# A change to a kernel

A Trainium2 kernel in Tile for eight cores. Each change is traced through the code before it is run; then its result is given, and at the end why.

## The inputs

From the reference program:

~~~python
kernel_name = 'mk_xattn_ffn_d1_seqx_r4_d8befa'
~~~

The reference program's inputs, by name, type and shape, before any split over the cores:

~~~text
x: bfloat16 [8, 256, 512]
ctx_2048: bfloat16 [8, 256, 512]
L0_xattn_time_decay: bfloat16 [512]
L0_xattn_time_first: bfloat16 [512]
L0_ffn_gate_w: bfloat16 [8, 512]
L0_ffn_w1: bfloat16 [8, 512, 2048]
L0_ffn_b1: bfloat16 [8, 2048]
L0_ffn_w2: bfloat16 [8, 2048, 512]
L0_ffn_b2: bfloat16 [8, 512]
~~~

## The kernel

This version passes the check below.

~~~python
import concourse.bass as bass
import concourse.tile as tile
from concourse import mybir
from concourse.masks import make_identity
from concourse.libnrt import get_dma_mask_from_physical, logical_to_physical_core_id, PhysicalAddress
F32 = mybir.dt.float32
BF16 = mybir.dt.bfloat16
F16 = mybir.dt.float16
U32 = mybir.dt.uint32
ACT = mybir.ActivationFunctionType
ALU = mybir.AluOpType
AX = mybir.AxisListType
EPS = 1e-5
UMAX = 75.0
SHIFT = 38.0
PRE = 3
W1_CHUNKS = [[(3, 2), (5, 3), (8, 4), (12, 4)], [(3, 5), (8, 4), (12, 4)]]
TINY = 1e-12
N_ENG = 8
PIECES = [(0, 0, 512), (1, 0, 256), (1, 256, 128), (1, 384, 128)]
AREAS = [(0, 0, 512, (0,)), (1, 0, 256, (1,)), (1, 256, 256, (2, 3))]
def input_shard_spec():
    m = ("core_a", "core_b", "hbm")
    return {"x": (m, None, None), "ctx_2048": (m, None, None)}
def _engines(mask, n):
    bits = [e for e in range(16) if mask >> e & 1][:n]
    assert len(bits) == n
    return sum(1 << e for e in bits)
class Pinned:
    def __init__(self, tc, eng):
        self.tc, self.eng = tc, eng
    def __getattr__(self, name):
        f = getattr(self.eng, name)
        return lambda *a, **k: self.tc.keep_in_program_order(f(*a, **k))
def kernel(tc, ins, outs):
    nc = tc.nc
    x, ctx = ins["x"], ins["ctx_2048"]
    td, tf = ins["L0_xattn_time_decay"], ins["L0_xattn_time_first"]
    gw, w1, b1 = ins["L0_ffn_gate_w"], ins["L0_ffn_w1"], ins["L0_ffn_b1"]
    w2, b2 = ins["L0_ffn_w2"], ins["L0_ffn_b2"]
    out = outs[0]
    with tc.sbuf_pool(name="sb", bufs=1) as sb, tc.sbuf_pool(name="wk", bufs=2) as wk:
        every = sb.tile([1, 8, 8], F32, name="every")
        gat = [sb.tile([128, 8, n], BF16, name=f"gat{i}") for i, (_, _, n, _) in enumerate(AREAS)]
        with tc.collective(
            replica_groups=[list(range(8))],
            shared_outs=[every[:], *[t[:] for t in gat]],
            sems=6,
        ) as cc:
            body(tc, nc, cc, sb, wk, every, gat, x, ctx, td, tf, gw, w1, b1, w2, b2, out)
def body(tc, nc, cc, sb, wk, every, gat, x, ctx, td, tf, gw, w1, b1, w2, b2, out):
    P = 128
    xt = sb.tile([P, 2, 512], BF16, name="xt")
    vt = sb.tile([P, 2, 512], BF16, name="vt")
    tdu = sb.tile([8, P], BF16, name="tdu")
    gwt = sb.tile([8, 512], BF16, name="gwt")
    b1t = sb.tile([P, P], BF16, name="b1t")
    pre = sb.tile([P, 8, 4, PRE * P], BF16, name="pre")
    xv = x[0].rearrange("(a p) c -> p a c", p=P)
    nc.sync.dma_start(out=xt[:, 0], in_=xv[:, 0])
    nc.scalar.dma_start(out=xt[:, 1], in_=xv[:, 1])
    nc.scalar.preload_act_table_set("natural_log_exp_and_others")
    nc.sync.dma_start(out=tdu[0:4, :], in_=td.rearrange("(g p) -> g p", p=P))
    nc.scalar.dma_start(out=tdu[4:8, :], in_=tf.rearrange("(g p) -> g p", p=P))
    nc.sync.dma_start(out=vt[:], in_=ctx[0].rearrange("(a p) c -> p a c", p=P))
    nc.sync.dma_start(out=gwt[:], in_=gw[:, :])
    nc.sync.dma_start(out=b1t[:], in_=b1.rearrange("e (f p) -> (e f) p", p=P))
    for e in range(8):
        nc.sync.dma_start(
            out=pre[:, e], in_=w1[e, :, 0 : PRE * P].rearrange("(kc p) f -> p kc f", p=P)
        )
    V, S, G_, T = (Pinned(tc, e) for e in (nc.vector, nc.scalar, nc.gpsimd, nc.tensor))
    idb = sb.tile([P, P], BF16, name="idb")
    make_identity(nc, idb[:])
    idh = sb.tile([P, P], F16, name="idh")
    V.tensor_copy(idh[:], idb[:])
    eps = sb.tile([P, 1], F32, name="eps")
    V.memset(eps[:], EPS)
    ones = sb.tile([P, P], BF16, name="ones")
    V.memset(ones[:], 1.0)
    h_tok = sb.tile([P, 2, 512], F32, name="h_tok")
    hnT = sb.tile([P, 4, 256], BF16, name="hnT")
    L = sb.tile([P, 2, 8], F32, name="L")
    b1T = sb.tile([P, P], F32, name="b1T")
    sel = sb.tile([1, 8], U32, name="sel")
    with tc.psum_pool(name="ps1", bufs=1) as ps1:
        AB = sb.tile([P, 4, 2, 257], BF16, name="AB")
        G_.memset(AB[:, :, 1, 0:1], TINY)
        st = sb.tile([P, 2, 6], F32, name="st")
        mv = sb.tile([P, 2, 2], F32, name="mv")
        rstd = sb.tile([P, 2], F32, name="rstd")
        xn = sb.tile([P, 2, 512], F16, name="xn")
        for a in range(2):
            V.bn_stats(st[:, a], xt[:, a])
        for a in range(2):
            V.bn_aggr(mv[:, a], st[:, a])
        xT = ps1.tile([P, 4, 256], BF16, name="xT", tag="xT")
        vT = ps1.tile([P, 4, 256], BF16, name="vT", tag="vT")
        xS = sb.tile([P, 4, 256], BF16, name="xS")
        vS = sb.tile([P, 4, 256], BF16, name="vS")
        tdT = ps1.tile([P, 8], BF16, name="tdT", tag="hL")
        for a in range(2):
            for g in range(4):
                T.transpose(xT[:, g, a * P : (a + 1) * P], xt[:, a, g * P : (g + 1) * P], idb[:])
        T.transpose(tdT[:], tdu[:], idb[0:8, 0:8])
        def v_in(g):
            for a in range(2):
                T.transpose(vT[:, g, a * P : (a + 1) * P], vt[:, a, g * P : (g + 1) * P], idb[:])
        for g in range(4):
            v_in(g)
        S.activation(rstd[:], mv[:, :, 1], ACT.Ln, bias=eps[:])
        S.activation(rstd[:], rstd[:], ACT.Exp, scale=-0.5)
        V.tensor_copy(xS[:, 0:2], xT[:, 0:2])
        par = sb.tile([P, 4], F32, name="par")
        V.tensor_scalar(par[:], tdT[:, 4:8], -UMAX, UMAX, ALU.max, ALU.min)
        V.tensor_copy(xS[:, 2:4], xT[:, 2:4])
        eu = sb.tile([P, 4], F32, name="eu")
        S.activation(eu[:], par[:], ACT.Exp)
        D = [sb.tile([P, P], BF16, name=f"D{g}") for g in range(4)]
        dec = sb.tile([P, 4], F32, name="dec")
        S.activation(dec[:], tdT[:, 0:4], ACT.Exp)
        S.activation(dec[:], dec[:], ACT.Exp, scale=-1.0)
        nmr = sb.tile([P, 1], F32, name="nmr")
        G_.tensor_scalar(nmr[:], mv[:, 1, 0:1], rstd[:, 1:2], -1.0, ALU.mult, ALU.mult)
        for a, g in ((0, 0), (1, 0), (0, 1)):
            c = slice(g * 256, g * 256 + 256)
            V.tensor_scalar(
                xn[:, a, c], xt[:, a, c], mv[:, a, 0:1], rstd[:, a : a + 1], ALU.subtract, ALU.mult
            )
        S.activation(
            xn[:, 1, 256:512], xt[:, 1, 256:512], ACT.Identity, bias=nmr[:], scale=rstd[:, 1:2]
        )
        for g in range(4):
            G_.tensor_scalar(D[g][:], idb[:], eu[:, g : g + 1], None, ALU.mult)
        ru = sb.tile([P, 4], F32, name="ru")
        V.tensor_scalar(ru[:], par[:], 0.0, None, ALU.max)
        for i in range(2):
            S.copy(vS[:, 2 * i : 2 * i + 2], vT[:, 2 * i : 2 * i + 2])
        kT, k_pair = [], []
        yT = sb.tile([P, 4, 256], BF16, name="yT")
        gT = sb.tile([P, 4, 16], BF16, name="gT")
        st2 = sb.tile([P, 2, 2, 6], F32, name="st2")
        M = sb.tile([P, 4], F32, name="M")
        bia = sb.tile([P, 4], F32, name="bia")
        F1 = sb.tile([P, 4, 256], BF16, name="F1")
        t1 = sb.tile([P, 4, 256], BF16, name="t1")
        nS = sb.tile([P, 3, 256], BF16, name="nS")
        r = sb.tile([P, 4, 256], BF16, name="r")
        lden = sb.tile([P, 4, 256], F32, name="lden")
        def early(n, tag):
            e = ps1.tile([P, 512], F32, name="early", tag=tag)
            for _ in range(n):
                T.matmul(e[:], idb[:], xt[:, 0], start=True, stop=True)
        def k_in(g):
            if g == 2:
                k23 = ps1.tile([P, 2, 256], F16, name="k23", tag="hK0")
                kT.extend((k23[:, 0], k23[:, 1]))
                k_pair.append(k23)
            if g < 2:
                kT.append(ps1.tile([P, 256], F16, name=f"kT{g}", tag=f"kT{g}")[:])
            for a in range(2):
                T.transpose(kT[g][:, a * P : (a + 1) * P], xn[:, a, g * P : (g + 1) * P], idh[:])
        def k_max(g):
            V.reduce_max(M[:, g : g + 1], kT[g], axis=AX.X, negate=True)
        def k_bias(g, n=1):
            V.scalar_tensor_tensor(
                bia[:, g : g + n], M[:, g : g + n], SHIFT, ru[:, g : g + n], ALU.add, ALU.subtract
            )
        def k_exp(g):
            S.activation(F1[:, g], kT[g], ACT.Exp, bias=bia[:, g : g + 1])
            if g == 2:
                G_.tensor_scalar(AB[:, :, 0, 0:1], vS[:, :, 0:1], TINY, None, ALU.mult)
            if g == 3:
                G_.tensor_tensor(g32[:], gTb[:], gmS[:].to_broadcast([P, 4, 8]), ALU.subtract)
                G_.tensor_copy(gT[:, :, 0:8], g32[:])
                G_.tensor_tensor(gT[:, :, 8:16], g32[:], gT[:, :, 0:8], ALU.subtract)
            G_.tensor_tensor(t1[:, g], F1[:, g], vS[:, g], ALU.mult)
        def scan(g, i, src):
            V.tensor_tensor_scan(
                AB[:, g, i, 1:257], dec[:, g : g + 1].to_broadcast([P, 256]), src[:, g], 0.0, ALU.mult, ALU.add
            )
        def sum2(dst, g, i, src):
            T.matmul(dst[:], idb[:], AB[:, g, i, 0:256], start=True, stop=False)
            T.matmul(dst[:], D[g][:], src[:, g], start=False, stop=True)
        def den(g):
            d = ps1.tile([P, 256], F32, name=f"den{g}", tag=("xT", "hL")[g % 2])
            sum2(d, g, 1, F1)
            S.activation(lden[:, g], d[:], ACT.Ln)
        def inv(g):
            S.activation(r[:, g], lden[:, g], ACT.Exp, scale=-1.0)
        def num(g):
            n = ps1.tile([P, 256], F32, name=f"num{g}", tag=("m1", "vT")[g % 2])
            sum2(n, g, 0, t1)
            return n
        def y_pool(g, n):
            S.copy(nS[:, g], n[:])
            G_.tensor_tensor(yT[:, g], nS[:, g], r[:, g], ALU.mult)
        def logit(src, g, first=False, last=False, halves=(0, 1)):
            for a in halves:
                T.matmul(
                    ST[:, a], src[:, g, a * P : (a + 1) * P], gT[:, g],
                    start=(first and a == 0), stop=(last and a == 1),
                )
        def h_add(g, halves=(0, 1)):
            for a in halves:
                T.matmul(
                    (hK, hX)[g // 2][a][:, g % 2 * P : (g % 2 + 1) * P],
                    yT[:, g, a * P : (a + 1) * P], idb[:], start=False, stop=(g % 2 == 1),
                )
        def x_part(i, tag):
            h = [ps1.tile([P, 256], F32, name=f"h{i}{a}", tag=f"{tag}{a}") for a in range(2)]
            for a in range(2):
                T.matmul(h[a][:], idb[:], xt[:, a, i * 256 : (i + 1) * 256], start=True, stop=False)
            return h
        def early(n, tag):
            e = ps1.tile([P, 512], F32, name="early", tag=tag)
            for _ in range(n):
                T.matmul(e[:], idb[:], xt[:, 0], start=True, stop=True)
        k_in(0)
        k_in(1)
        gP = ps1.tile([P, 4, 8], BF16, name="gP", tag="m1")
        for g in range(4):
            T.transpose(gP[:, g], gwt[:, g * P : (g + 1) * P], idb[0:8, 0:8])
        k_in(2)
        k_in(3)
        early(1, "xT")
        gTb = sb.tile([P, 4, 8], BF16, name="gTb")
        S.copy(gTb[:], gP[:])
        k_max(0)
        k_bias(0)
        k_max(1)
        V.reduce_max(M[:, 2:4], k_pair[0][:], axis=AX.X, negate=True)
        k_bias(1)
        k_exp(0)
        k_exp(1)
        gm = ps1.tile([P, 8], F32, name="gm", tag="m1")
        for g in range(4):
            T.matmul(gm[:], ones[:], gTb[:, g], start=(g == 0), stop=(g == 3))
        b1P = ps1.tile([P, P], BF16, name="b1P", tag="hL")
        T.transpose(b1P[:], b1t[:], idb[:])
        early(1, "xT")
        early(1, "xT")
        scan(0, 1, F1)
        k_bias(2, 2)
        gmS = sb.tile([P, 1, 8], F32, name="gmS")
        g32 = sb.tile([P, 4, 8], F32, name="g32")
        S.mul(gmS[:, 0], gm[:], 1.0 / 512)
        S.copy(b1T[:], b1P[:])
        k_exp(2)
        den(0)
        early(1, "hL")
        scan(0, 0, t1)
        inv(0)
        k_exp(3)
        n0 = num(0)
        y_pool(0, n0)
        scan(1, 1, F1)
        den(1)
        inv(1)
        hK = x_part(0, "hK")
        scan(1, 0, t1)
        n1 = num(1)
        y_pool(1, n1)
        hX = x_part(1, "kT")
        scan(2, 1, F1)
        den(2)
        inv(2)
        scan(3, 1, F1)
        den(3)
        inv(3)
        scan(2, 0, t1)
        n2 = num(2)
        ST = ps1.tile([P, 2, 16], F32, name="ST", tag="xT")
        for g in range(4):
            logit(xS, g, first=(g == 0))
        h_add(0)
        scan(3, 0, t1)
        h_add(1)
        n3 = num(3)
        V.tensor_tensor(yT[:, 2], n2[:], r[:, 2], ALU.mult)
        V.bn_stats(st2[:, 0, 0], hK[0][:])
        logit(yT, 0)
        logit(yT, 1)
        h_add(2)
        for a in range(2):
            c = slice(a * P, (a + 1) * P)
            V.tensor_tensor(yT[:, 3, c], n3[:, c], r[:, 3, c], ALU.mult)
            h_add(3, (a,))
        V.bn_stats(st2[:, 1, 0], hK[1][:])
        S.copy(h_tok[:, 0, 0:256], hK[0][:])
        logit(yT, 2)
        logit(yT, 3, last=True)
        for a in range(2):
            V.bn_stats(st2[:, a, 1], hX[a][:])
        warm = ps1.tile([P, PRE * P], F32, name="warm", tag="hL")
        def spin(e):
            T.matmul(warm[:], idb[:], pre[:, e, 0, :], start=True, stop=True)
        mv2 = sb.tile([P, 2, 2], F32, name="mv2")
        rs2 = sb.tile([P, 2], F32, name="rs2")
        stS = sb.tile([P, 2, 16], F32, name="stS")
        S.copy(stS[:], ST[:])
        S.copy(h_tok[:, 0, 256:512], hX[0][:])
        Lr = sb.tile([P, 2, 8], F32, name="Lr")
        G_.tensor_tensor(Lr[:], stS[:, :, 0:8], stS[:, :, 8:16], ALU.add)
        for a in range(2):
            V.bn_aggr(mv2[:, a], st2[:, a])
        S.activation(rs2[:], mv2[:, :, 1], ACT.Ln, bias=eps[:])
        S.activation(rs2[:], rs2[:], ACT.Exp, scale=-0.5)
        ls = ps1.tile([1, 8], F32, name="ls", tag="m1")
        for a in range(2):
            T.matmul(ls[:], rs2[:, a : a + 1], Lr[:, a], start=(a == 0), stop=(a == 1))
        for a in range(2):
            G_.tensor_scalar(L[:, a], Lr[:, a], rs2[:, a : a + 1], None, ALU.mult)
        hn = sb.tile([P, 2, 512], BF16, name="hn")
        def hn_part(c):
            V.tensor_scalar(
                hn[:, 0, c * 256 : (c + 1) * 256], h_tok[:, 0, c * 256 : (c + 1) * 256], mv2[:, 0, 0:1], rs2[:, 0:1],
                ALU.subtract, ALU.mult,
            )
        nmr2 = sb.tile([P, 1], F32, name="nmr2")
        V.scalar_tensor_tensor(nmr2[:], mv2[:, 1, 0:1], -1.0, rs2[:, 1:2], ALU.mult, ALU.mult)
        mine = sb.tile([1, 8], F32, name="mine")
        V.tensor_copy(mine[:], ls[:])
        for c in range(2):
            hn_part(c)
            S.activation(
                hn[:, 1, c * 256 : (c + 1) * 256], (hK, hX)[c][1][:], ACT.Identity, bias=nmr2[:], scale=rs2[:, 1:2]
            )
        inc = cc.remote_dma_broadcast_einops(
            every[:], mine[:], remote_sem=cc.sems[0], repeat="R p f -> S p R f", local_sem=cc.sems[5]
        )
        cc.wait_inc(
            cc.sems[5], nc.gpsimd.remote_dma_broadcast_local_sem_inc,
            acquire_for_writing=[mine[:]], block_collective=True,
        )
        cc.wait_inc(cc.sems[0], inc, acquire=[every[:]])
        hnP = [ps1.tile([P, 2, 256], BF16, name=f"hnP{i}", tag=t) for i, t in enumerate(("vT", "m1"))]
        for e in range(2):
            spin(e)
        for i in range(2):
            for a in range(2):
                for g in range(2):
                    c = (2 * i + g) * P
                    T.transpose(hnP[i][:, g, a * P : (a + 1) * P], hn[:, a, c : c + P], idb[:])
        S.copy(hnT[:, 0:2], hnP[0][:])
        for c in range(2):
            S.copy(h_tok[:, 1, c * 256 : (c + 1) * 256], (hK, hX)[c][1][:])
        S.preload_act_table_set("gelu_apprx_tanh_and_others")
        spin(2)
        tot = sb.tile([1, 8], F32, name="tot")
        V.reduce_sum(tot[:], every[:].rearrange("p s e -> p e s"), axis=AX.X)
        top = sb.tile([1, 8], F32, name="top")
        V.max(top[:], tot[:])
        V.max_index(sel[:], top[:], tot[:])
        V.tensor_copy(hnT[:, 2:4], hnP[1][:])
        w1s = [
            [sb.tile([P, 4, n * P], BF16, name=f"w1s{k}{c}") for c, (_, n) in enumerate(W1_CHUNKS[k])]
            for k in range(2)
        ]
        w2s = [sb.tile([P, 16, 512], BF16, name=f"w2s{k}") for k in range(2)]
        es, ep, ev = [], [], []
        def load_w1(k, c):
            f0, n = W1_CHUNKS[k][c]
            nc.sync.dma_start(
                out=w1s[k][c][:],
                in_=w1[bass.ds(es[k], 1), :, f0 * P : (f0 + n) * P].rearrange(
                    "o (kc p) f -> p (o kc) f", p=P
                ),
            )
        def load_w2(k, c):
            nc.sync.dma_start(
                out=w2s[k][:, c * 4 : (c + 1) * 4],
                in_=w2[bass.ds(es[k], 1), c * 512 : (c + 1) * 512, :].rearrange(
                    "o (f p) d -> p (o f) d", p=P
                ),
            )
        def experts(engine):
            _, v = nc.values_load_multi_w_load_instructions(
                sel[0:1, 0:2], engines=[engine], min_val=0, max_val=7,
                skip_runtime_bounds_check_because="max_index over 8 values is below 8",
            )
            return v
        es.extend(experts(mybir.EngineType.SP))
        for k in range(2):
            for c in range(len(W1_CHUNKS[k])):
                load_w1(k, c)
        b2s = sb.tile([P, 2, 512], BF16, name="b2s")
        for c in range(4):
            load_w2(0, c)
        for k in range(2):
            nc.sync.dma_start(out=b2s[:, k], in_=b2[bass.ds(es[k], 1), :].to_broadcast([P, 512]))
        for c in range(4):
            load_w2(1, c)
        ev.extend(experts(mybir.EngineType.DVE))
        b1sel = sb.tile([P, 2, 16], F32, name="b1sel")
        for k in range(2):
            nc.vector.tensor_copy(b1sel[:, k], b1T[:, bass.ds(ev[k] * 16, 16)])
        dl = sb.tile([P, 2, 1], F32, name="dl")
        nc.vector.tensor_copy(dl[:], L[:, :, bass.ds(ev[0], 1)])
        nc.vector.tensor_tensor(dl[:], dl[:], L[:, :, bass.ds(ev[1], 1)], ALU.subtract)
        rw = sb.tile([P, 2, 2], F32, name="rw")
        G = [sb.tile([P, 16, 256], BF16, name=f"G{k}") for k in range(2)]
        acc = sb.tile([P, 2, 512], F32, name="acc")
        y0 = [ps1.tile([P, 512], F32, name=f"y0{a}", tag=f"hK{a}") for a in range(2)]
        y1 = []
        blocks = []
        def mm1(k, ft):
            ps = ps1.tile([P, 256], F32, name="hps", tag=("xT", "hL", "m1", "vT")[len(blocks) % 4])
            blocks.append((k, ft))
            for kc in range(4):
                if ft < PRE:
                    w = pre[:, bass.ds(ep[k], 1), kc, ft * P : (ft + 1) * P].rearrange("p o f -> p (o f)")
                else:
                    c = max(i for i, (f0, _) in enumerate(W1_CHUNKS[k]) if f0 <= ft)
                    f = ft - W1_CHUNKS[k][c][0]
                    w = w1s[k][c][:, kc, f * P : (f + 1) * P]
                T.matmul(ps[:], w, hnT[:, kc], start=(kc == 0), stop=(kc == 3))
            nc.scalar.activation(
                G[k][:, ft], ps[:], ACT.Gelu_apprx_tanh, bias=b1sel[:, k, ft : ft + 1]
            )
        def mm2(dst, k, a, c0, n):
            for ft in range(16):
                T.matmul(
                    dst, G[k][:, ft, a * P : (a + 1) * P], w2s[k][:, ft, c0 : c0 + n],
                    start=(ft == 0), stop=(ft == 15),
                )
        def first(a, c0, n):
            mm2(y0[a][:, c0 : c0 + n], 0, a, c0, n)
            nc.vector.scalar_tensor_tensor(
                acc[:, a, c0 : c0 + n], y0[a][:, c0 : c0 + n], rw[:, 0, a : a + 1],
                h_tok[:, a, c0 : c0 + n], ALU.mult, ALU.add,
            )
        ov = out.rearrange("r (a p) c -> a p r c", a=2)
        o_area = [sb.tile([P, n], BF16, name=f"o{j}") for j, (_, _, n, _) in enumerate(AREAS)]
        def second(i):
            a, c0, n = PIECES[i]
            j = next(j for j, q in enumerate(AREAS) if i in q[3])
            a0, d0 = AREAS[j][1:3]
            y1.append(ps1.tile([P, n], F32, name=f"y1{i}", tag=("hL", "kT1", "m1", "xT")[i]))
            mm2(y1[i][:], 1, a, c0, n)
            o = o_area[j][:, c0 - a0 : c0 - a0 + n]
            nc.vector.scalar_tensor_tensor(
                o, y1[i][:], rw[:, 1, a : a + 1], acc[:, a, c0 : c0 + n], ALU.mult, ALU.add
            )
            for arm in tc.SwitchCoreId([mybir.EngineType.Pool, mybir.EngineType.SP, mybir.EngineType.Activation]):
                rank = arm.logical % 8
                if rank == 0:
                    if i != AREAS[j][3][-1]:
                        continue
                    for q in AREAS[j][3]:
                        cc.wait_inc(cc.sems[1 + q], 7 * N_ENG, acquire=[gat[j][:]])
                    nc.scalar.dma_start(out=ov[a, :, 0, a0 : a0 + d0], in_=o_area[j][:])
                    nc.sync.dma_start(out=ov[a, :, 1:8, a0 : a0 + d0], in_=gat[j][:, 1:8])
                else:
                    me = int(arm) % 128
                    to = logical_to_physical_core_id(arm.logical - rank, arm.node_id_4, trn_type="TRN2")
                    pa = PhysicalAddress.from_phys(to, node_id=arm.node_id_4)
                    cc.remote_dma(
                        gat[j][:, rank, c0 - a0 : c0 - a0 + n],
                        o,
                        remote_sem=cc.sems[1 + i],
                        pid=pa.pnc,
                        routing_id=pa.rid,
                        dma_engine_mask=_engines(get_dma_mask_from_physical(me, to), N_ENG),
                    )
        ep.extend(experts(mybir.EngineType.PE))
        for k in range(2):
            for ft in range(PRE):
                mm1(k, ft)
        for k in range(2):
            for ft in range(PRE, 16):
                mm1(k, ft)
        nc.scalar.activation(rw[:, 0, :], dl[:, :, 0], ACT.Tanh, scale=0.5)
        nc.scalar.activation(rw[:, 1, :], dl[:, :, 0], ACT.Tanh, scale=-0.5)
        nc.vector.tensor_scalar(rw[:], rw[:], 0.5, 0.5, ALU.mult, ALU.add)
        for a in range(2):
            for k in range(2):
                nc.vector.scalar_tensor_tensor(
                    h_tok[:, a], b2s[:, k],
                    rw[:, k, a : a + 1], h_tok[:, a], ALU.mult, ALU.add,
                )
        first(0, 0, 512)
        first(1, 0, 256)
        second(0)
        second(1)
        first(1, 256, 256)
        for i in range(2, 4):
            second(i)
~~~

## The check

Each version is built for the chip and then run in the instruction-level simulator with its race detector on. The run must end, and the outputs must be finite and agree with the reference within bounds. A version can fail by a data race, a semaphore race, a deadlock, NaN or inf, wrong values, a read of memory that it has not written, or a refusal by the build. The simulator fills memory that was never written with NaN and refuses most reads of bytes that still belong to an earlier tile. Tile gives a tile its slot at its first write; tiles of one tag take their slots in the order in which the code first writes them, while other ready work may be reordered; a deadlock over slots is found when the kernel is built. The race detector takes semaphore waits and drains, with what follows from them, as order. Queue order serves between TensorE's matmuls and transposes, except in the row-tile case below; on another engine it does not order a compute instruction's write after an earlier compute instruction's read, whatever the distance. It also counts as data races, when nothing orders them, two engines on one PSUM bank and 32-partition quadrant, reads included; two matmuls from different row tiles of one tiling mode into one bank and quadrant; and two Pool instructions in which different Q7 cores both read or both write the same 16 partitions, the cores being counted from each operand's start partition. A wait on an engine's compute instruction covers its earlier compute instructions. Most reads of SBUF or PSUM bytes last written under another tensor's name are refused, padding included.

## Change 1, to the kernel above

~~~diff
--- before.py
+++ after.py
@@ -90,12 +90,8 @@
         mv = sb.tile([P, 2, 2], F32, name="mv")
         rstd = sb.tile([P, 2], F32, name="rstd")
         xn = sb.tile([P, 2, 512], F16, name="xn")
-        for a in range(2):
-            V.bn_stats(st[:, a], xt[:, a])
-        for a in range(2):
-            V.bn_aggr(mv[:, a], st[:, a])
         xT = ps1.tile([P, 4, 256], BF16, name="xT", tag="xT")
-        vT = ps1.tile([P, 4, 256], BF16, name="vT", tag="vT")
+        vT = [ps1.tile([P, 2, 256], BF16, name=f"vT{i}", tag=t) for i, t in enumerate(("vT", "hK1"))]
         xS = sb.tile([P, 4, 256], BF16, name="xS")
         vS = sb.tile([P, 4, 256], BF16, name="vS")
         tdT = ps1.tile([P, 8], BF16, name="tdT", tag="hL")
@@ -103,40 +99,57 @@
             for g in range(4):
                 T.transpose(xT[:, g, a * P : (a + 1) * P], xt[:, a, g * P : (g + 1) * P], idb[:])
         T.transpose(tdT[:], tdu[:], idb[0:8, 0:8])
-        def v_in(g):
-            for a in range(2):
-                T.transpose(vT[:, g, a * P : (a + 1) * P], vt[:, a, g * P : (g + 1) * P], idb[:])
-        for g in range(4):
-            v_in(g)
-        S.activation(rstd[:], mv[:, :, 1], ACT.Ln, bias=eps[:])
-        S.activation(rstd[:], rstd[:], ACT.Exp, scale=-0.5)
-        V.tensor_copy(xS[:, 0:2], xT[:, 0:2])
-        par = sb.tile([P, 4], F32, name="par")
-        V.tensor_scalar(par[:], tdT[:, 4:8], -UMAX, UMAX, ALU.max, ALU.min)
-        V.tensor_copy(xS[:, 2:4], xT[:, 2:4])
-        eu = sb.tile([P, 4], F32, name="eu")
-        S.activation(eu[:], par[:], ACT.Exp)
-        D = [sb.tile([P, P], BF16, name=f"D{g}") for g in range(4)]
-        dec = sb.tile([P, 4], F32, name="dec")
-        S.activation(dec[:], tdT[:, 0:4], ACT.Exp)
-        S.activation(dec[:], dec[:], ACT.Exp, scale=-1.0)
-        nmr = sb.tile([P, 1], F32, name="nmr")
-        G_.tensor_scalar(nmr[:], mv[:, 1, 0:1], rstd[:, 1:2], -1.0, ALU.mult, ALU.mult)
-        for a, g in ((0, 0), (1, 0), (0, 1)):
+        def v_in(i):
+            for g in range(2):
+                for a in range(2):
+                    c = (2 * i + g) * P
+                    T.transpose(vT[i][:, g, a * P : (a + 1) * P], vt[:, a, c : c + P], idb[:])
+        def norm(a, g):
             c = slice(g * 256, g * 256 + 256)
             V.tensor_scalar(
                 xn[:, a, c], xt[:, a, c], mv[:, a, 0:1], rstd[:, a : a + 1], ALU.subtract, ALU.mult
             )
+        kT = [ps1.tile([P, 256], F16, name=f"kT{g}", tag=f"kT{g}")[:] for g in range(2)]
+        k23 = ps1.tile([P, 2, 256], F16, name="k23", tag="hK0")
+        kT.extend((k23[:, 0], k23[:, 1]))
+        def k_in(g, a):
+            T.transpose(kT[g][:, a * P : (a + 1) * P], xn[:, a, g * P : (g + 1) * P], idh[:])
+        par = sb.tile([P, 4], F32, name="par")
+        eu = sb.tile([P, 4], F32, name="eu")
+        dec = sb.tile([P, 4], F32, name="dec")
+        for a in range(2):
+            V.bn_stats(st[:, a], xt[:, a])
+            if a == 1:
+                V.tensor_scalar(par[:], tdT[:, 4:8], -UMAX, UMAX, ALU.max, ALU.min)
+                S.activation(eu[:], par[:], ACT.Exp)
+            V.bn_aggr(mv[:, a], st[:, a])
+            S.activation(rstd[:, a : a + 1], mv[:, a, 1:2], ACT.Ln, bias=eps[:])
+            if a == 1:
+                S.activation(dec[:], tdT[:, 0:4], ACT.Exp)
+            S.activation(rstd[:, a : a + 1], rstd[:, a : a + 1], ACT.Exp, scale=-0.5)
+        S.activation(dec[:], dec[:], ACT.Exp, scale=-1.0)
+        v_in(0)
+        norm(0, 0)
+        k_in(0, 0)
+        k_in(1, 0)
+        norm(0, 1)
+        norm(1, 0)
+        k_in(0, 1)
+        k_in(1, 1)
+        v_in(1)
+        ru = sb.tile([P, 4], F32, name="ru")
+        V.tensor_scalar(ru[:], par[:], 0.0, None, ALU.max)
+        V.tensor_copy(xS[:, 0:2], xT[:, 0:2])
+        nmr = sb.tile([P, 1], F32, name="nmr")
+        G_.tensor_scalar(nmr[:], mv[:, 1, 0:1], rstd[:, 1:2], -1.0, ALU.mult, ALU.mult)
+        D = [sb.tile([P, P], BF16, name=f"D{g}") for g in range(4)]
+        for g in range(3):
+            G_.tensor_scalar(D[g][:], idb[:], eu[:, g : g + 1], None, ALU.mult)
+        S.copy(vS[:, 0], vT[0][:, 0])
         S.activation(
             xn[:, 1, 256:512], xt[:, 1, 256:512], ACT.Identity, bias=nmr[:], scale=rstd[:, 1:2]
         )
-        for g in range(4):
-            G_.tensor_scalar(D[g][:], idb[:], eu[:, g : g + 1], None, ALU.mult)
-        ru = sb.tile([P, 4], F32, name="ru")
-        V.tensor_scalar(ru[:], par[:], 0.0, None, ALU.max)
-        for i in range(2):
-            S.copy(vS[:, 2 * i : 2 * i + 2], vT[:, 2 * i : 2 * i + 2])
-        kT, k_pair = [], []
+        S.copy(vS[:, 1], vT[0][:, 1])
         yT = sb.tile([P, 4, 256], BF16, name="yT")
         gT = sb.tile([P, 4, 16], BF16, name="gT")
         st2 = sb.tile([P, 2, 2, 6], F32, name="st2")
@@ -151,15 +164,6 @@
             e = ps1.tile([P, 512], F32, name="early", tag=tag)
             for _ in range(n):
                 T.matmul(e[:], idb[:], xt[:, 0], start=True, stop=True)
-        def k_in(g):
-            if g == 2:
-                k23 = ps1.tile([P, 2, 256], F16, name="k23", tag="hK0")
-                kT.extend((k23[:, 0], k23[:, 1]))
-                k_pair.append(k23)
-            if g < 2:
-                kT.append(ps1.tile([P, 256], F16, name=f"kT{g}", tag=f"kT{g}")[:])
-            for a in range(2):
-                T.transpose(kT[g][:, a * P : (a + 1) * P], xn[:, a, g * P : (g + 1) * P], idh[:])
         def k_max(g):
             V.reduce_max(M[:, g : g + 1], kT[g], axis=AX.X, negate=True)
         def k_bias(g, n=1):
@@ -169,11 +173,8 @@
         def k_exp(g):
             S.activation(F1[:, g], kT[g], ACT.Exp, bias=bia[:, g : g + 1])
             if g == 2:
+                G_.tensor_scalar(D[3][:], idb[:], eu[:, 3:4], None, ALU.mult)
                 G_.tensor_scalar(AB[:, :, 0, 0:1], vS[:, :, 0:1], TINY, None, ALU.mult)
-            if g == 3:
-                G_.tensor_tensor(g32[:], gTb[:], gmS[:].to_broadcast([P, 4, 8]), ALU.subtract)
-                G_.tensor_copy(gT[:, :, 0:8], g32[:])
-                G_.tensor_tensor(gT[:, :, 8:16], g32[:], gT[:, :, 0:8], ALU.subtract)
             G_.tensor_tensor(t1[:, g], F1[:, g], vS[:, g], ALU.mult)
         def scan(g, i, src):
             V.tensor_tensor_scan(
@@ -183,7 +184,7 @@
             T.matmul(dst[:], idb[:], AB[:, g, i, 0:256], start=True, stop=False)
             T.matmul(dst[:], D[g][:], src[:, g], start=False, stop=True)
         def den(g):
-            d = ps1.tile([P, 256], F32, name=f"den{g}", tag=("xT", "hL")[g % 2])
+            d = ps1.tile([P, 256], F32, name=f"den{g}", tag=("hK1", "hL")[g % 2])
             sum2(d, g, 1, F1)
             S.activation(lden[:, g], d[:], ACT.Ln)
         def inv(g):
@@ -216,30 +217,29 @@
             e = ps1.tile([P, 512], F32, name="early", tag=tag)
             for _ in range(n):
                 T.matmul(e[:], idb[:], xt[:, 0], start=True, stop=True)
-        k_in(0)
-        k_in(1)
         gP = ps1.tile([P, 4, 8], BF16, name="gP", tag="m1")
         for g in range(4):
             T.transpose(gP[:, g], gwt[:, g * P : (g + 1) * P], idb[0:8, 0:8])
-        k_in(2)
-        k_in(3)
-        early(1, "xT")
+        for a in range(2):
+            for g in (2, 3):
+                k_in(g, a)
+        early(1, "hL")
         gTb = sb.tile([P, 4, 8], BF16, name="gTb")
-        S.copy(gTb[:], gP[:])
         k_max(0)
         k_bias(0)
         k_max(1)
-        V.reduce_max(M[:, 2:4], k_pair[0][:], axis=AX.X, negate=True)
+        V.reduce_max(M[:, 2:4], k23[:], axis=AX.X, negate=True)
         k_bias(1)
         k_exp(0)
+        S.copy(gTb[:], gP[:])
         k_exp(1)
+        S.copy(vS[:, 2:4], vT[1][:])
         gm = ps1.tile([P, 8], F32, name="gm", tag="m1")
         for g in range(4):
             T.matmul(gm[:], ones[:], gTb[:, g], start=(g == 0), stop=(g == 3))
         b1P = ps1.tile([P, P], BF16, name="b1P", tag="hL")
         T.transpose(b1P[:], b1t[:], idb[:])
-        early(1, "xT")
-        early(1, "xT")
+        early(2, "hK1")
         scan(0, 1, F1)
         k_bias(2, 2)
         gmS = sb.tile([P, 1, 8], F32, name="gmS")
@@ -247,40 +247,43 @@
         S.mul(gmS[:, 0], gm[:], 1.0 / 512)
         S.copy(b1T[:], b1P[:])
         k_exp(2)
+        k_exp(3)
         den(0)
         early(1, "hL")
         scan(0, 0, t1)
         inv(0)
-        k_exp(3)
         n0 = num(0)
         y_pool(0, n0)
+        G_.tensor_tensor(g32[:], gTb[:], gmS[:].to_broadcast([P, 4, 8]), ALU.subtract)
+        G_.tensor_copy(gT[:, :, 0:8], g32[:])
+        G_.tensor_tensor(gT[:, :, 8:16], g32[:], gT[:, :, 0:8], ALU.subtract)
         scan(1, 1, F1)
         den(1)
         inv(1)
-        hK = x_part(0, "hK")
         scan(1, 0, t1)
         n1 = num(1)
         y_pool(1, n1)
-        hX = x_part(1, "kT")
         scan(2, 1, F1)
         den(2)
         inv(2)
         scan(3, 1, F1)
         den(3)
+        hK = x_part(0, "hK")
+        hX = x_part(1, "kT")
         inv(3)
         scan(2, 0, t1)
         n2 = num(2)
-        ST = ps1.tile([P, 2, 16], F32, name="ST", tag="xT")
-        for g in range(4):
-            logit(xS, g, first=(g == 0))
+        S.copy(xS[:, 2:4], xT[:, 2:4])
         h_add(0)
         scan(3, 0, t1)
         h_add(1)
         n3 = num(3)
         V.tensor_tensor(yT[:, 2], n2[:], r[:, 2], ALU.mult)
         V.bn_stats(st2[:, 0, 0], hK[0][:])
-        logit(yT, 0)
-        logit(yT, 1)
+        ST = ps1.tile([P, 2, 16], F32, name="ST", tag="hL")
+        for g in range(2):
+            logit(xS, g, first=(g == 0))
+            logit(yT, g)
         h_add(2)
         for a in range(2):
             c = slice(a * P, (a + 1) * P)
@@ -288,11 +291,12 @@
             h_add(3, (a,))
         V.bn_stats(st2[:, 1, 0], hK[1][:])
         S.copy(h_tok[:, 0, 0:256], hK[0][:])
-        logit(yT, 2)
-        logit(yT, 3, last=True)
+        for g in range(2, 4):
+            logit(xS, g)
+            logit(yT, g, last=(g == 3))
         for a in range(2):
             V.bn_stats(st2[:, a, 1], hX[a][:])
-        warm = ps1.tile([P, PRE * P], F32, name="warm", tag="hL")
+        warm = ps1.tile([P, PRE * P], F32, name="warm", tag="xT")
         def spin(e):
             T.matmul(warm[:], idb[:], pre[:, e, 0, :], start=True, stop=True)
         mv2 = sb.tile([P, 2, 2], F32, name="mv2")
@@ -335,8 +339,8 @@
         )
         cc.wait_inc(cc.sems[0], inc, acquire=[every[:]])
         hnP = [ps1.tile([P, 2, 256], BF16, name=f"hnP{i}", tag=t) for i, t in enumerate(("vT", "m1"))]
-        for e in range(2):
-            spin(e)
+        for e in range(8):
+            T.matmul(warm[:, 0:96], idb[:], pre[:, e, 0, 0:96], start=True, stop=True)
         for i in range(2):
             for a in range(2):
                 for g in range(2):
~~~

### Trace

1. The diff in order.
 - The `bn_stats`/`bn_aggr` loops move down. `vT` becomes two tiles `[P,2,256]` BF16, in tags `vT` and `hK1`.
 - `v_in(i)`, `norm(a,g)` and `k_in(g,a)` are new forms. `kT`/`k23` are made earlier, in tags `kT0`, `kT1` and `hK0`.
 - `rstd` is computed one column at a time, with `par`, `eu` and `dec` interleaved.
 - `vS` is copied in three parts. `D[3]` moves into `k_exp(2)`.
 - The `g32`/`gT` block moves after `y_pool(0, n0)`.
 - `den` for even g goes from tag `xT` to `hK1`. The `early` fillers use `hL` and `hK1`.
 - `k_exp(3)` moves ahead of `den(0)`. `x_part` moves after `den(3)`.
 - `xS[:, 2:4]` is copied by ScalarE, late.
 - `ST` goes to tag `hL`, `warm` to `xT`, and the logit order changes. Two `spin` calls become eight matmuls on `warm[:, 0:96]`.

2. PSUM space. The tags are xT, vT, hL, m1, kT0, kT1, hK0 and hK1, eight in all. The largest tile in each is at most 2 KiB per partition: `xT` is 4·256·2 = 2048, `vT[i]` 1024, `early` 2048. Eight banks exist, and no tag is added.

3. Statistics. Vector order is bn_stats 0, bn_aggr 0, bn_stats 1, `par`, bn_aggr 1. ScalarE order is Ln 0, Exp 0, `eu`, Ln 1, `dec` from `tdT[:, 0:4]`, Exp 1, then the second `dec`. Can this cycle? `par` needs `tdT`, which PE writes after the eight `xT` transposes, and those need only loads and `idb`. `eu` needs `par`, and Ln 1 needs `mv[:, 1]`; each points back to an earlier issue. Both engines read the `tdT` bank, but `dec` sits behind `eu` on ScalarE, and `eu` waits for `par`, so the two reads cannot meet.

4. Normalisation and transposes. `norm(0,0)` fills `xn[:,0,0:256]`, and `k_in(0,0)`, `k_in(1,0)` read columns 0:128 and 128:256 of it. `norm(1,0)` precedes `k_in(0,1)` and `k_in(1,1)`. For g = 2, 3, a = 0 reads `norm(0,1)`'s output, and a = 1 reads the ScalarE Identity output, issued before the `for g in (2, 3)` loop. All four quarters of `xn` therefore have writers ahead of their readers. `kT[0]`, `kT[1]` and both halves of `k23` are fully written before `k_max(0)`, `k_max(1)` and `V.reduce_max(M[:, 2:4], k23[:], ...)`.

5. Does split `vT` leave a gap in `vS`? With i = 0, c is 0 and 128; with i = 1, c is 256 and 384. Column blocks 0..3 are covered for both a. `vS[:,0]` and `vS[:,1]` come from `vT[0]`, and `vS[:,2:4]` from `vT[1]`. Pool's `t1` for g = 0 reads `vS[:,0]` and for g = 1 reads `vS[:,1]`, both copied earlier. The first read of blocks 2 and 3 is `AB[:, :, 0, 0:1]` in `k_exp(2)`, after `S.copy(vS[:, 2:4], vT[1][:])`. No byte is read unwritten.

6. Tag `hK1` by first write: `vT1`, `early(2, "hK1")`, `den0`, `den2`, `hK[1]`, then the later `y01`. The filler waits for the `vS[:, 2:4]` copy, which on ScalarE follows `k_exp(1)`. That needs `k_bias(1)`, which needs Vector maxima over transposes PE issued before the filler, so there is no cycle. `den2` waits for `lden[:,0]`; `hK[1]` waits for `lden[:,2]`, issued in `den(2)`, ahead of `x_part(0, "hK")`.

7. Tag `hL`: `tdT`, filler, `b1P`, filler, `den1`, `den3`, `ST`, later `hps`. The first filler waits for `par` and `dec`, both early. The second waits for `S.copy(b1T[:], b1P[:])`, which is ahead of `den(0)`. `den3` waits for `lden[:,1]`, and `ST` for `lden[:,3]`, before `inv(3)`. The order closes. `tdT`'s K = 8 transpose and the full-row matmuls share this bank only across completed reads.

8. Tag `xT`: the transposed input now lives until ScalarE's `S.copy(xS[:, 2:4], xT[:, 2:4])`. Its successor is `warm`, first written after the collective wait. Then `hps` block 0 follows `spin(2)` on the same engine. `m1` is gP, gm, n0, n2, ls, hnP1; `S.copy(gTb[:], gP[:])` now follows `k_exp(0)`, still before the gm matmuls. `vT` is `vT0`, n1, n3, hnP0, with `vT0` read in two early copies. `hK0` is `k23`, `hK[0]`; `k_exp(2)` and `k_exp(3)` both precede `x_part`. kT0 and kT1 pass to `hX` after `k_exp(0)` and `k_exp(1)`.

9. Could moving `gT` starve a logit? Pool does `g32` and `gT` after `y_pool(0)`, needing `gmS` and `gTb`, both ScalarE results issued earlier. The first logit comes after `h_add(1)`, so a dependency on `gT` points back. `D[3]` is written in `k_exp(2)`, and its first user is `den(3)`. Similarly `eu[:, 3:4]` is long finished.

10. Moving `k_exp(3)` before `den(0)`: it needs `bia[:, 3]` from `k_bias(2, 2)`, issued after `scan(0, 1, F1)`, and that scan needs only F1[0] and `dec`. ScalarE reaches it without needing PE's den. `num(0)` then needs `scan(0,0)`, fed by Pool's t1, and the `AB` column, both from earlier calls.

11. The `ST` flags. Only xS g = 0, a = 0 has start; it clears the bank's bits. The Trainium skill's PSUM page states that a later matmul without that flag overwrites where the bit is clear, so a = 1's first matmul overwrites its 16 columns. The order is xS0, yT0, xS1, yT1, then xS2, yT2, xS3, yT3, with stop on yT3, a = 1: eight terms per half, as the sum requires. h_add groups run in other banks. `xS[:, 0:2]` and `xS[:, 2:4]` are both written before their use.

12. `hK` sums: start in `x_part`, then `h_add(0)` and `h_add(1)`. Each `h_add` addresses 128 columns of the bank, where the identity product set the bits, so it adds. `bn_stats(st2[:, 0, 0], hK[0])` is issued after `h_add(1)`; a PE–Vector wait joins them.

13. Eight warm-up matmuls: idb 128×128 against `pre[:, e, 0, 0:96]` into 96 fp32 columns. Every `pre[:, e]` has its load, none depending on PE, and nothing reads `warm`. The wait costs time only.

14. Weighing. No place left a missing writer, an unordered pair or a slot cycle; values are the same sums in another order. The riskiest new access is the reuse of `hK1` while `vT[1]` is still wanted, closed by `S.copy(vS[:, 2:4], vT[1][:])` standing ahead of `early(2, "hK1")`. The forecast is that the version passes.

Verdict before the run: it passes the check (chance of passing: 88 in 100).

### Result

The version passed the check.

## Why change 1 passed

A near version read memory that it had not written, or went out of bounds:

~~~text
concourse.bass_interp.WorkerFailure: Worker process crashed during simulation: 1 (exit code 1), 2 (exit code 1), 3 (exit code 1), 4 (exit code 1), 5 (exit code 1), 6 (exit code 1), 7 (exit code 1), 8 (exit code 1)
Worker 1 raised RuntimeError: Attempt to read data for sbuf tensor par_172 (id: 32) accessed memory that's uninitialized
(The other workers' errors are in this exception's `raised`, and on stderr.)
~~~

From that version to this one:

~~~diff
--- before.py
+++ after.py
@@ -122,4 +122,5 @@
             if a == 1:
                 V.tensor_scalar(par[:], tdT[:, 4:8], -UMAX, UMAX, ALU.max, ALU.min)
+                S.activation(eu[:], par[:], ACT.Exp)
             V.bn_aggr(mv[:, a], st[:, a])
             S.activation(rstd[:, a : a + 1], mv[:, a, 1:2], ACT.Ln, bias=eps[:])
@@ -127,6 +128,4 @@
                 S.activation(dec[:], tdT[:, 0:4], ACT.Exp)
             S.activation(rstd[:, a : a + 1], rstd[:, a : a + 1], ACT.Exp, scale=-0.5)
-            if a == 0:
-                S.activation(eu[:], par[:], ACT.Exp)
         S.activation(dec[:], dec[:], ACT.Exp, scale=-1.0)
         v_in(0)
~~~

The place that the near version broke is the interleaved statistics loop. In the change `par` is created before the loop but written only in the second trip, by `V.tensor_scalar(par[:], tdT[:, 4:8], ...)` under `if a == 1:`. Its reader `S.activation(eu[:], par[:], ACT.Exp)` stands on the next line in the same arm, so a write precedes the read in program order and Tile makes ScalarE wait for VectorE.

The near version put that reader under `if a == 0:`, after the first `rstd` exponential. In trip 0 nothing had written `par`, and its writer came a trip later in the code. Tile can order a read only after writes already traced, so the read got no producer. The message names it: "sbuf tensor par_172 ... accessed memory that's uninitialized". The rule comes from the check's text: memory never written is not to be read. The differing lines are only those two placements of the `eu` line and the `if a == 0:` above the old one.

The two reads of the `tdT` bank are ordered as well: `dec` reads it on ScalarE behind `eu`, which waits for VectorE's read in `par`. The PSUM page calls two engines reading one bank and quadrant at once a collision.

The other moved buffers keep a slot order that closes: `vT1` in `hK1` is copied out by `S.copy(vS[:, 2:4], vT[1][:])`, printed before `early(2, "hK1")`.

On a chip. No chip run of this version is shown, and a pass in the simulator leaves that open.

The trace in hindsight. The forecast was right. Step 3 decided it: it lists `par` before `eu` and finds that each need "points back to an earlier issue", the property the near version lost. Step 14 named another place, the reuse of `hK1`, as riskiest; the near run points to `par` instead, though step 3 had closed it.

Step 8 is false in "first written after the collective wait" as an order in time: `cc.wait_inc` holds no engine by default, and these matmuls read `pre` and `idb`, not `every`. `warm` does stand after it in the code, so the slot order in `xT` is unaffected.

The pass settles, for the simulator, the doubts over slot order, the `ST` flags and the moved `gT`.

To carry over. When straight-line setup is folded into a loop with `if a == ...` arms, unroll the loop and check that each buffer's first read comes after its first write in traced order, since Tile orders a read only after writes traced before it.
